# A change to a kernel

A Trainium2 kernel in raw Bass. Each change is traced through the code before it is run; then its result is given, and at the end why.

## The inputs

The reference program's inputs, by name, type and shape:

~~~text
x: float32 [32, 128, 128]
ctx_2048: float32 [32, 128, 256]
itok_Bx1_68_817: int32 [32, 1]
g_xattn: float32 [1]
g_ffn: float32 [1]
L0_xattn_b: float32 [128]
L0_ffn_wi: float32 [512, 128]
L0_ffn_bi: float32 [512]
L0_ffn_wo: float32 [128, 512]
L0_ffn_bo: float32 [128]
L0_ffn_lora_A: float32 [8, 16, 128]
L0_ffn_lora_B: float32 [8, 512, 16]
L0_ffn_gate_w: float32 [8, 128]
L0_ffn_gate_b: float32 [8]
~~~

## The kernel

This version passes the check below. Parts that the changes do not touch are left out, as marked.

~~~python
from contextlib import ExitStack
import concourse.bass as bass
from concourse import mybir
ALU = mybir.AluOpType
ACT = mybir.ActivationFunctionType
AX = mybir.AxisListType
F32 = mybir.dt.float32
F32R = mybir.dt.float32r
BF16 = mybir.dt.bfloat16
I32 = mybir.dt.int32
MASK = -1.0e12
EPS = 1.0e-5
QPART = [0, 0, 1, 1, 0, 2]
KPART = [0, 1, 0, 1, 2, 0]
TERM_STEP = 15
BIAS_ROW = 120
MAX_ROW = 125
PARTS = 3
def flamingo(nc, x, ctx, seq_len, g_xattn, g_ffn, b, wi, bi, wo, bo, lora_a, lora_b, gate_w, gate_b, out):
    B, S, D = x.shape
    H = 16
    DH = D // H
    F = wi.shape[0]
    E, R, _ = lora_a.shape
    FC = F // 128
    PAIRS = B // 2
    QUADS = B // 4
    SLOTS = 3
    CH = 4
    G = 4
    GT = 4
    GROUPS = B // GT
    UW = E * R + E
    STACK_DMAS = 11
    es = ExitStack()
    with es:
        def sb(name, shape, dt):
            return es.enter_context(nc.sbuf_tensor(name, shape, dt))
        def psum(name, shape, dt):
            return es.enter_context(nc.psum_tensor(name, shape, dt))
        def sem(name):
            return es.enter_context(nc.semaphore(name))
        X = sb("X", [128, B, D], F32)
        V = sb("V", [128, B, D], F32)
# ... lines 45 to 83 left out
        V_SPENT = 3 * FC + 1
        wi_in = V[:, 0:FC, :]
        wo_in = V[:, FC:2 * FC, :].rearrange("p c d -> p (c d)")
        b_in = V[:, 2 * FC:3 * FC, :].rearrange("p c (e r) -> p c e r", e=E)
        a_in = V[:, 3 * FC, :]
        gw_in = sb("gw_in", [E, D], F32)
        wiT = sb("wiT", [128, FC, 128], F32)
        woT = sb("woT", [128, FC, 128], F32)
        bT = sb("bT", [128, FC, 128], F32)
        wi_part = sb("wi_part", [128, 2, FC, 128], F32R)
        b_part = sb("b_part", [128, 2, FC, 128], F32R)
        agT = sb("agT", [128, UW], F32)
        bi_col = sb("bi_col", [128, FC], F32)
        nbi_col = sb("nbi_col", [128, FC], F32)
        bi_wide = sb("bi_wide", [128, FC, 128], F32)
        bo_rows = sb("bo_rows", [128, D], F32)
        shift = sb("shift", [128, D], F32)
        gb_rows = sb("gb_rows", [128, E], F32)
        first = sb("first", [128, E], F32)
        stats2 = sb("stats2", [128, GT, 6], F32)
        mv2 = sb("mv2", [128, GT, 2], F32)
        veps2 = sb("veps2", [128, GT], F32)
        rstd2 = sb("rstd2", [128, GT], F32)
        nmean2 = sb("nmean2", [128, GT], F32)
        lg = sb("lg", [128, GT, E], F32)
        lmax = sb("lmax", [128, GT], F32)
        lsh = sb("lsh", [128, GT, E], F32)
        lexp = sb("lexp", [128, GT, E], F32)
        lsum = sb("lsum", [128, GT], F32)
        score = sb("score", [128, GT, E], F32)
        top = sb("top", [128, 2, GT], F32)
        tie = sb("tie", [128, GT, E], F32)
        key = sb("key", [128, GT], F32)
        hot = sb("hot", [128, 2, GT, E], F32)
        hot_diff = sb("hot_diff", [128, GT, E], F32)
        gate = sb("gate", [128, 2, GT], F32)
        lent = ExitStack()
        stack = lent.enter_context(nc.sbuf_tensor("stack", [128, SLOTS, H, 1024], BF16))
        lent.close()
        xhat2 = sb("xhat2", [128, GT, D], F32)
        xT = sb("xT", [128, 2, 512], F32)
        x_part = sb("x_part", [128, 2, 2, 512], F32R)
        u = sb("u", [128, 2, GT, E, R], F32)
        u_part = sb("u_part", [128, 2, 2, 512], F32R)
        h1 = sb("h1", [128, 2, 512], F32)
        hsum = sb("hsum", [128, FC, 512], F32)
        base = sb("base", [128, GT, D], F32)
        res = sb("res", [128, 2, GT, D], F32)
        bank = [psum(f"bank{i}", [128, 512], F32) for i in range(7)]
        bank_max = psum("bank_max", [128, 1024], BF16)
        sc1 = bank[0:2]
        sc2 = bank[2:4]
        o_acc, qk_t, o_t = bank[4:7]
        bank_out = bank_max[:, :].bitcast(F32)
        s_x = [sem(f"s_x{i}") for i in range(QUADS)]
        s_v = [sem(f"s_v{i}") for i in range(QUADS)]
        s_k = [sem(f"s_k{i}") for i in range(2)]
        s_seq = sem("s_seq")
        s_b = sem("s_b")
        s_gates = sem("s_gates")
        s_w = sem("s_w")
        s_pool_const = sem("s_pool_const")
        s_dve_const = sem("s_dve_const")
        s_bias = sem("s_bias")
        s_line = sem("s_line")
        s_zero = [sem(f"s_zero{i}") for i in range(SLOTS)]
        s_fixed = [sem(f"s_fixed{i}") for i in range(SLOTS)]
        s_tanh = sem("s_tanh")
        s_wT = sem("s_wT")
        s_wTc = sem("s_wTc")
        s_shift = sem("s_shift")
        s_stat = sem("s_stat")
        s_var = sem("s_var")
        s_scale = sem("s_scale")
# ... lines 158 to 172 left out
        s_mTc = sem("s_mTc")
        s_sc2 = sem("s_sc2")
        s_exp = sem("s_exp")
        s_vpad = sem("s_vpad")
        s_pv = sem("s_pv")
        s_oc = sem("s_oc")
        s_oT = sem("s_oT")
        s_norm = sem("s_norm")
        s_stat2 = sem("s_stat2")
        s_pow2 = sem("s_pow2")
        s_xh2 = sem("s_xh2")
        s_xT = sem("s_xT")
        s_xTc = sem("s_xTc")
        s_ug = sem("s_ug")
        s_gate = sem("s_gate")
        s_gexp = sem("s_gexp")
        s_u = sem("s_u")
        s_uT = sem("s_uT")
        s_uTc = sem("s_uTc")
        s_w_lo = sem("s_w_lo")
        s_x_hi = sem("s_x_hi")
        s_x_lo = sem("s_x_lo")
        s_u_lo = sem("s_u_lo")
        s_a = sem("s_a")
        s_h1 = sem("s_h1")
        s_d = sem("s_d")
        s_hs = sem("s_hs")
        s_o = sem("s_o")
        s_fin = sem("s_fin")
        s_out = [sem("s_out0"), sem("s_out1")]
        LEAD = 4
        BATCHES = [(0, 4), (4, 8), (8, 16), (16, 24), (24, B)]
        NNORM = 5
        NMS = 4
        NST2 = 10
        NGATE = 21
        NFIN = 2 * GT
        POOL_CONSTS = 10
        words = stack[:, :, :, :].bitcast(F32)
        def pair_cols(t, p):
            return t[:, (p // 2) % 2, :, 256 * (p % 2):256 * (p % 2) + 256]
        def halves(t):
            return t[:, :].rearrange("p (s c) -> p s c", s=2)
        def v_window(n, c, g):
            at = (c * G + g) * 32
            return vpad[:, n % 2, at:at + 32]
        def v_column(c):
            return (DH + 1) * c if c < CH - 1 else 0
        def chunk_bank(i):
            return bank[i % 3]
        def bank_cols(t):
            return t[:, :].rearrange("p (j k) -> p j k", j=G)
        block = es.enter_context(nc.Block())
        @block.sync
        def _(sp):
            ctx_t = ctx.rearrange("b s d -> s b d")
            x_t = x.rearrange("b s d -> s b d")
            def load_k(Q):
                if Q >= 2:
                    sp.wait_ge(s_kperm, 2 * (Q - 1))
                sp.dma_start(kin[:, Q % 2, :, :], ctx_t[:, 4 * Q:4 * Q + 4, 0:D]).then_inc(s_k[Q % 2], 16)
            def load_x(Q):
                sp.dma_start(X[:, 4 * Q:4 * Q + 4, :], x_t[:, 4 * Q:4 * Q + 4, :]).then_inc(s_x[Q], 16)
            def load_v(Q):
                sp.dma_start(V[:, 4 * Q:4 * Q + 4, :], ctx_t[:, 4 * Q:4 * Q + 4, D:2 * D]).then_inc(s_v[Q], 16)
            def rows_of_ones(s):
                sp.wait_ge(s_zero[s], 4)
                sp.dma_start(stack[BIAS_ROW:BIAS_ROW + PARTS, s, :, 0:512],
                             onesb[0:PARTS, None, :].to_broadcast([PARTS, H, 512])).then_inc(s_fixed[s], 16)
                sp.dma_start(stack[MAX_ROW:MAX_ROW + PARTS, s, :, 512:1024],
                             onesb[0:PARTS, None, :].to_broadcast([PARTS, H, 512])).then_inc(s_fixed[s], 16)
            def rows(s, r, lo, hi):
                return stack[r:r + TERM_STEP * (DH - 1) + 1:TERM_STEP, s, :, lo:hi]
            def bias_to_stack(Q):
                if Q >= SLOTS:
                    sp.wait_ge(s_sc2, 4 * CH * (Q - SLOTS + 1))
                sp.dma_start(stack[BIAS_ROW:BIAS_ROW + PARTS, Q % SLOTS, :, 512:1024],
                             bias_line[:, None, 512 * Q:512 * Q + 512].to_broadcast([PARTS, H, 512])
                             ).then_inc(s_stack[Q % SLOTS], 16)
            def part_to_stack(Q, i, products=range(len(QPART))):
                s, t = Q % SLOTS, Q % 2
                sp.wait_ge((s_t1, s_t2, s_t3)[i], 2 * (Q + 1))
                for r in products:
                    if QPART[r] == i and KPART[r] == i:
                        sp.dma_start(rows(s, r, 0, 1024),
                                     part[i][:, t, :, :].rearrange("p s c -> p (s c)")).then_inc(s_stack[s], 16)
                    elif QPART[r] == i:
                        sp.dma_start(rows(s, r, 0, 512), part[i][:, t, 0, :]).then_inc(s_stack[s], 16)
                    elif KPART[r] == i:
                        sp.dma_start(rows(s, r, 512, 1024), part[i][:, t, 1, :]).then_inc(s_stack[s], 16)
            def max_to_stack(p):
                sp.wait_ge(s_mTc, p + 1)
                c0 = 256 * (p % 2)
                sp.dma_start(stack[MAX_ROW:MAX_ROW + PARTS, (p // 2) % SLOTS, :, c0:c0 + 256],
                             max_rows[:, p % 2, :]).then_inc(s_maxrow[p % 4], 16)
            def load_weights():
                sp.wait_ge(s_vpad, 2 * CH + 2 * V_SPENT)
                sp.dma_start(wi_in[:, :, :], wi.rearrange("(c p) d -> p c d", p=128)).then_inc(s_w, 16)
                sp.dma_start(wo_in[:, :], wo).then_inc(s_w, 16)
                for c in range(FC):
                    sp.dma_start(b_in[:, c, :, :],
                                 lora_b[:, c * 128:(c + 1) * 128, :].rearrange("e p r -> p e r")).then_inc(s_w, 16)
                sp.dma_start(a_in[:, :], lora_a.rearrange("e r d -> (e r) d")).then_inc(s_w, 16)
                sp.dma_start(gw_in[:, :], gate_w).then_inc(s_w, 16)
                with nc.allow_non_contiguous_dma(reason="512 biases to columns, once"):
                    sp.dma_start(bi_col[:, :], bi.rearrange("(c p) -> p c", p=128)).then_inc(s_w, 16)
                sp.dma_start(bo_rows[:, :], bo.rearrange("(o k) -> o k", o=1).to_broadcast([128, D])).then_inc(s_w, 16)
                sp.dma_start(gb_rows[:, :], gate_b.rearrange("(o k) -> o k", o=1).to_broadcast([128, E])).then_inc(s_w, 16)
            load_x(0)
            load_k(0)
            load_x(1)
            load_k(1)
            sp.dma_start(b_rows[:, :], b.rearrange("(o k) -> o k", o=1).to_broadcast([B, S])).then_inc(s_b, 16)
            for Q in range(2, QUADS):
                load_x(Q)
# ... lines 288 to 301 left out
            for q in range(PAIRS + 1):
                Q = q // 2 + 1
# ... lines 304 to 318 left out
                if q == 9:
                    load_weights()
            for g in range(GROUPS):
                sp.wait_ge(s_fin, NFIN * (g + 1))
                sp.dma_start(out.rearrange("b s d -> s b d")[:, GT * g:GT * g + GT, :],
                             res[:, g % 2, :, :]).then_inc(s_out[g % 2], 16)
            sp.wait_ge(s_out[0], 16 * (GROUPS // 2))
            sp.wait_ge(s_out[1], 16 * (GROUPS // 2))
        @block.gpsimd
        def _(pool):
# ... lines 329 to 333 left out
            for m in (ident, identb):
                pool.affine_select(out=m[:, :], in_=m[:, :], compare_op=ALU.not_equal, fill=1.0, base=0,
                                   pattern=[[-1, 128]], channel_multiplier=1).then_inc(s_pool_const, 1)
            pool.memset(half_neg[:, :], -0.5).then_inc(s_pool_const, 1)
            pool.iota(key_id[:, :], pattern=[[1, S]], base=0, channel_multiplier=0,
                      allow_small_or_imprecise_dtypes=True).then_inc(s_pool_const, 1)
            pool.iota(first[:, :], pattern=[[-1, E]], base=E, channel_multiplier=0,
                      allow_small_or_imprecise_dtypes=True).then_inc(s_pool_const, 1)
            def ones_beside_v():
                pool.memset(vpad[:, :, :], 0.0).then_inc(s_pool_const, 1)
                pool.wait_ge(s_pool_const, POOL_CONSTS)
                for s in range(2):
                    for c in range(CH):
                        for g in range(G):
                            at = (c * G + g) * 32 + v_column(c) + DH
                            last = pool.memset(vpad[:, s, at:at + 1], 1.0)
                        last.then_inc(s_vpad, 1)
            def perm(t):
                return t.rearrange("p b (h d) -> p b d h", h=H)
            def rsqrt(k):
                lo, hi = BATCHES[k]
                pool.wait_ge(s_var, k + 1)
                if k == 0:
                    pool.wait_ge(s_pool_const, 7)
                pool.tensor_tensor(rstd[:, lo:hi], veps[:, lo:hi], half_neg[:, lo:hi], ALU.pow).then_inc(s_pow, 1)
            def permute_k(p):
                pool.wait_ge(s_k[(p // 2) % 2], 16 * (p // 4 + 1))
                if p >= 2:
                    pool.wait_ge(s_qkT, p - 1)
                pool.tensor_copy(kperm[:, p % 2, :, :].rearrange("p b (d h) -> p b d h", h=H),
                                 perm(kin[:, (p // 2) % 2, 2 * (p % 2):2 * (p % 2) + 2, :])).then_inc(s_kperm, 1)
            def normalise(p):
                batch = [2 * p < hi for lo, hi in BATCHES].index(True)
                pool.wait_ge(s_scale, 2 * (batch + 1))
                if p >= 2:
                    pool.wait_ge(s_qkT, p - 1)
                for i in range(2):
                    pool.tensor_scalar(xhat[:, p % 2, i, :].rearrange("p (d h) -> p d h", h=H),
                                       X[:, 2 * p + i, :].rearrange("p (h d) -> p d h", h=H),
                                       qmul[:, 2 * p + i:2 * p + i + 1], qadd[:, 2 * p + i:2 * p + i + 1],
                                       ALU.mult, ALU.add).then_inc(s_xhat, 1)
            def place_v(n):
                if n % 4 == 0:
                    pool.wait_ge(s_v[n // 4], 16)
                if n >= 2:
                    pool.wait_ge(s_pv, CH * (n - 1))
                else:
                    pool.wait_ge(s_vpad, 2 * CH)
                v = V[:, n, :].rearrange("p (c g d) -> p c g d", c=CH, g=G)
# ... lines 383 to 387 left out
            def first_rest(p):
                pool.wait_ge(s_full, p - LEAD + 1)
                pool.wait_ge(s_t2, p)
                pool.wait_ge(s_t3, p)
                pool.tensor_tensor(halves(rest), halves(full), pair_cols(part[0], p), ALU.subtract).then_inc(s_rest, 1)
            def third_part(p):
                pool.wait_ge(s_t2, p + 1)
                pool.tensor_tensor(pair_cols(part[2], p), halves(rest), pair_cols(part[1], p),
                                   ALU.subtract).then_inc(s_t3, 1)
# ... lines 397 to 400 left out
                normalise(p)
            ones_beside_v()
            rsqrt(2)
            for q in range(PAIRS + 3):
                if q + 4 < PAIRS:
                    if q in (4, 8):
                        rsqrt(2 + q // 4)
                    permute_k(q + 4)
                if 0 <= 2 * q - 3 < B:
                    place_v(2 * q - 3)
                if q + 4 < PAIRS:
                    normalise(q + 4)
                if LEAD <= q + 3 < PAIRS:
                    first_rest(q + 3)
                if 0 <= 2 * q - 2 < B:
                    place_v(2 * q - 2)
                if LEAD <= q + 3 < PAIRS:
                    third_part(q + 3)
            for whole, parts, ready in ((wiT, wi_part, 2), (bT, b_part, 5)):
                pool.wait_ge(s_wTc, ready)
                pool.tensor_tensor(parts[:, 1, :, :], whole[:, :, :], parts[:, 0, :, :], ALU.subtract).then_inc(s_w_lo, 1)
            for g in range(-1, GROUPS):
                if g + 1 < GROUPS:
                    pool.wait_ge(s_stat2, NST2 * (g + 1) + 9)
                    pool.tensor_tensor(rstd2[:, :], veps2[:, :], half_neg[:, 0:GT], ALU.pow).then_inc(s_pow2, 1)
                if g >= 0:
                    pool.wait_ge(s_x_hi, g + 1)
                    pool.tensor_tensor(x_part[:, g % 2, 1, :], xT[:, g % 2, :], x_part[:, g % 2, 0, :],
                                       ALU.subtract).then_inc(s_x_lo, 1)
        @block.scalar
        def _(act):
            act.dma_start(seq_row[:, :], seq_len.rearrange("b o -> o b").to_broadcast([128, B])).then_inc(s_seq, 16)
            act.dma_start(seq_col[:, :], seq_len).then_inc(s_seq, 16)
            act.dma_start(gates[:, 0:1], g_xattn.rearrange("(o k) -> o k", o=1).to_broadcast([128, 1])).then_inc(s_gates, 16)
            act.dma_start(gates[:, 1:2], g_ffn.rearrange("(o k) -> o k", o=1).to_broadcast([128, 1])).then_inc(s_gates, 16)
            def zero(s, quarter):
                dst = words[:, s, H // 4 * quarter:H // 4 * (quarter + 1), :]
                act.activation(dst, zeros[:, 0:1, None].to_broadcast([128, H // 4, 512]), ACT.Copy).then_inc(s_zero[s], 1)
            def copy_weights(i):
                dst = (wiT, woT, bT)[i][:, :, :].rearrange("p c f -> p (c f)") if i < 3 else agT[:, :]
                act.wait_ge(s_wT, i + 1)
                act.activation(dst, qk_t[:, 0:dst.shape[1]], ACT.Copy).then_inc(s_wTc, 1)
                if i in (0, 2):
                    hi = (wi_part, None, b_part)[i][:, 0, :, :].rearrange("p c f -> p (c f)")
                    act.activation(hi, qk_t[:, :], ACT.Copy).then_inc(s_wTc, 1)
            def first_part(p):
                act.wait_ge(s_qkT, p + 1)
                if p >= 4:
                    old = p // 2 - 2
                    act.wait_ge(s_stack[old % SLOTS], 16 * STACK_DMAS * (old // SLOTS + 1))
                act.activation(pair_cols(part[0], p), halves(qk_t), ACT.Copy).then_inc(s_t1, 1)
            def float_copy(p):
                act.wait_ge(s_rest, p)
                act.activation(full[:, :], qk_t[:, :], ACT.Copy).then_inc(s_full, 1)
            def second_part(p):
                act.wait_ge(s_rest, p + 1)
                act.activation(pair_cols(part[1], p), halves(rest), ACT.Copy).then_inc(s_t2, 1)
            def exps(n, c):
                i = CH * n + c
                act.wait_ge(s_sc2, i + 1)
                if i >= 4:
                    act.wait_ge(s_pv, i - 3)
                act.activation(probs[:, i % 4, :], sc2[i % 2][:, :], ACT.Exp).then_inc(s_exp, 1)
            def copy_o(n):
                act.wait_ge(s_pv, CH * (n + 1))
                if n >= 2:
                    act.wait_ge(s_oT, n - 1)
                act.activation(o_rows[:, n % 2, :], o_acc[:, 0:256], ACT.Copy).then_inc(s_oc, 1)
            def copy_max(p):
                act.wait_ge(s_mT, p + 1)
                if p >= 2:
                    act.wait_ge(s_maxrow[(p - 2) % 4], 16 * ((p - 2) // 4 + 1))
                act.activation(max_rows[:, p % 2, :], bank_max[0:PARTS * H, 0:256], ACT.Copy).then_inc(s_mTc, 1)
# ... lines 474 to 485 left out
            for q in range(PAIRS + 3):
                for i in range(2):
                    n = 2 * (q - 2) + i
                    for c in range(CH):
# ... lines 490 to 493 left out
                        if i == 0:
# ... lines 495 to 500 left out
                            if c == 3 and 0 <= q - (PAIRS - 3) < 4:
                                copy_weights(q - (PAIRS - 3))
                        else:
                            if c == 2 and LEAD <= q + 3 < PAIRS:
                                second_part(q + 3)
            def normalise(g):
                act.wait_ge(s_stat2, NST2 * (g + 1))
                act.wait_ge(s_pow2, g + 1)
                if g >= 1:
                    act.wait_ge(s_xT, g)
                for t in range(GT):
                    act.activation(xhat2[:, t, :], X[:, GT * g + t, :], ACT.Identity, bias=nmean2[:, t:t + 1],
                                   scale=rstd2[:, t:t + 1]).then_inc(s_xh2, 1)
            def copy_xT(g):
                act.wait_ge(s_xT, g + 1)
                if g >= 2:
                    act.wait_ge(s_d, FC * (g - 1))
                act.activation(xT[:, g % 2, :], qk_t[:, :], ACT.Copy).then_inc(s_xTc, 1)
                act.activation(x_part[:, g % 2, 0, :], qk_t[:, :], ACT.Copy).then_inc(s_x_hi, 1)
            def gate_exp(g):
                act.wait_ge(s_gate, NGATE * g + 4)
                act.activation(lexp[:, :, :], lsh[:, :, :], ACT.Exp).then_inc(s_gexp, 1)
            def copy_uT(g):
                for i, src in enumerate((qk_t, o_t)):
                    act.wait_ge(s_uT, 2 * g + i + 1)
                    if g >= 1:
                        act.wait_ge(s_d, FC * g)
                    act.activation(u_part[:, i, 0, :], src[:, :], ACT.Copy).then_inc(s_uTc, 1)
            def relu(g, c):
                i = FC * g + c
                act.wait_ge(s_a, i + 1)
                if i >= 2:
                    act.wait_ge(s_hs, i - 1)
                act.activation(h1[:, i % 2, :], chunk_bank(i)[:, :], ACT.Relu,
                               bias=bi_col[:, c:c + 1]).then_inc(s_h1, 1)
            for g in range(-2, GROUPS):
                if 0 <= g + 1 < GROUPS:
                    copy_xT(g + 1)
                if g >= 0:
                    relu(g, 0)
                    relu(g, 1)
                if 0 <= g + 1 < GROUPS:
                    gate_exp(g + 1)
                if g >= 0:
                    relu(g, 2)
                    relu(g, 3)
                if 0 <= g + 2 < GROUPS:
                    normalise(g + 2)
                if 0 <= g + 1 < GROUPS:
                    copy_uT(g + 1)
        @block.tensor
        def _(pe):
            pe.wait_ge(s_pool_const, 6)
            def transpose_weights(k):
                if k == 0:
                    pe.wait_ge(s_w, 16 * 11)
                    pe.wait_ge(s_full, PAIRS - LEAD)
                else:
                    pe.wait_ge(s_wTc, (2, 3, 5, 6)[k - 1])
                if k == 3:
                    pe.transpose(qk_t[:, 0:128], a_in[:, :], ident[:, :])
                    mm = pe.transpose(qk_t[:, 128:UW], gw_in[:, :], ident[0:E, 0:E])
                elif k == 4:
                    pe.wait_ge(s_shift, 2)
                    for c in range(FC):
                        mm = pe.matmul(qk_t[:, 0:D], bi_wide[:, c, :], woT[:, c, :], start=(c == 0), stop=(c == FC - 1))
                else:
                    for c in range(FC):
                        src = (wi_in[:, c, :], wo_in[:, c * 128:(c + 1) * 128],
                               b_in[:, c, :, :].rearrange("p e r -> p (e r)"))[k]
                        mm = pe.transpose(qk_t[:, c * 128:(c + 1) * 128], src, ident[:, :])
                mm.then_inc(s_wT, 1)
            def transpose_k(p):
                pe.wait_ge(s_kperm, p + 1)
                if p > LEAD:
                    pe.wait_ge(s_full, p - LEAD)
                elif p >= 1:
                    pe.wait_ge(s_rest, p)
                for i in range(2):
                    pe.transpose(qk_t[:, 256 + i * 128:256 + (i + 1) * 128], kperm[:, p % 2, i, :], ident[:, :])
            def transpose_q(p):
                pe.wait_ge(s_xhat, 2 * (p + 1))
                for i in range(2):
                    mm = pe.transpose(qk_t[:, i * 128:(i + 1) * 128], xhat[:, p % 2, i, :], ident[:, :])
                mm.then_inc(s_qkT, 1)
# ... lines 586 to 599 left out
            def transpose_max(p):
                pe.wait_ge(s_msplit, NMS * (p + 1))
                if p >= 1:
                    pe.wait_ge(s_mTc, p)
                for i in range(2):
                    mm = pe.transpose(bank_max[0:PARTS * H, i * 128:(i + 1) * 128],
                                      max_part[:, p % 2, i, :, :].rearrange("p t h -> p (t h)"), identb[:, :])
                mm.then_inc(s_mT, 1)
            def pass2(n, c):
                i, p, s = CH * n + c, n // 2, (n // 4) % SLOTS
                if c == 0 and n % 2 == 0:
                    pe.wait_ge(s_maxrow[p % 4], 16 * (p // 4 + 1))
                if i >= 2:
                    pe.wait_ge(s_exp, i - 1)
                q0 = (n % 4) * 128
                for j in range(G):
                    h = c * G + j
                    mm = pe.matmul(sc2[i % 2][:, j * 128:(j + 1) * 128], stack[:, s, h, 512 + q0:640 + q0],
                                   stack[:, s, h, q0:q0 + 128], start=True, stop=True)
                mm.then_inc(s_sc2, 1)
            def weigh_v(n, c):
# ... lines 621 to 625 left out
                pe.wait_ge(s_exp, i + 1)
                c0 = 128 if c == CH - 1 else 0
                for j in range(G):
                    mm = pe.matmul(o_acc[32 * j:32 * j + 32, c0:c0 + 128], v_window(n, c, j),
# ... lines 630 to 632 left out
            def transpose_o(n):
                pe.wait_ge(s_oc, n + 1)
                if n >= 1:
                    pe.wait_ge(s_norm, NNORM * (n - 1) + 4)
                for i in range(2):
                    mm = pe.transpose(o_t[:, i * 128:(i + 1) * 128], o_rows[:, n % 2, i * 128:(i + 1) * 128], ident[:, :])
                mm.then_inc(s_oT, 1)
            def behind(j):
                if 0 <= j < CH * B:
                    weigh_v(j // CH, j % CH)
# ... lines 643 to 668 left out
            def transpose_x(g):
                pe.wait_ge(s_xh2, GT * (g + 1))
                if g >= 1:
                    pe.wait_ge(s_u_lo, 2 * g - 1)
                for t in range(GT):
                    mm = pe.transpose(qk_t[:, t * 128:(t + 1) * 128], xhat2[:, t, :], ident[:, :])
                mm.then_inc(s_xT, 1)
            def lora_and_gates(g):
                pe.wait_ge(s_xTc, g + 1)
                if g >= 1:
                    pe.wait_ge(s_u, 4 * g)
                for t in range(GT):
                    c0 = (t % 2) * UW
                    mm = pe.matmul(bank[3 + t // 2][:, c0:c0 + UW], xT[:, g % 2, t * 128:(t + 1) * 128], agT[:, :],
                                   start=True, stop=True)
                mm.then_inc(s_ug, 1)
            def transpose_u(g):
                for i, dst in enumerate((qk_t, o_t)):
                    pe.wait_ge(s_u, 4 * g + 2 * (i + 1))
                    if i == 0:
                        pe.wait_ge(s_x_hi, g + 1)
                    elif g >= 1:
                        pe.wait_ge(s_u_lo, 2 * g)
                    for t in range(GT):
                        mm = pe.transpose(dst[:, t * 128:(t + 1) * 128],
                                          u[:, i, t, :, :].rearrange("p e r -> p (e r)"), ident[:, :])
                    mm.then_inc(s_uT, 1)
            def three(dst, w, v, start, stop, closed=False):
                for k, (a, b) in enumerate(((0, 0), (0, 1), (1, 0))):
                    mm = pe.matmul(dst, w[a], v[b], start=(start and k == 0), stop=(closed or (stop and k == 2)),
                                   skip_group_check=closed)
                return mm
            def first_expert(g, c):
                i = FC * g + c
                if c == 0:
                    pe.wait_ge(s_x_lo, g + 1)
                if i >= 3:
                    pe.wait_ge(s_hs, i - 2)
                three(chunk_bank(i)[:, :], [wi_part[:, k, c, :] for k in range(2)],
                      [x_part[:, g % 2, k, :] for k in range(2)], True, False)
                if c == 0:
                    pe.wait_ge(s_u_lo, 2 * g + 1)
                three(chunk_bank(i)[:, :], [b_part[:, k, c, :] for k in range(2)],
                      [u_part[:, 0, k, :] for k in range(2)], False, True).then_inc(s_a, 1)
            def second_expert(g, c):
                i = FC * g + c
                if c == 0:
                    pe.wait_ge(s_u_lo, 2 * g + 2)
                pe.wait_ge(s_h1, i + 1)
                three(chunk_bank(i)[:, :], [b_part[:, k, c, :] for k in range(2)],
                      [u_part[:, 1, k, :] for k in range(2)], False, True, closed=True).then_inc(s_d, 1)
            def out_weights(g):
                pe.wait_ge(s_hs, FC * (g + 1))
                if g >= 1:
                    pe.wait_ge(s_fin, NFIN * g)
                for t in range(GT):
                    for c in range(FC):
                        mm = pe.matmul(bank_out[:, t * 128:(t + 1) * 128], hsum[:, c, t * 128:(t + 1) * 128], woT[:, c, :],
                                       start=(c == 0), stop=(c == FC - 1))
                mm.then_inc(s_o, 1)
            pe.wait_ge(s_norm, NNORM * B)
            pe.wait_ge(s_shift, 3)
            pe.wait_ge(s_w_lo, 2)
            for g in range(-1, GROUPS):
                if g + 1 < GROUPS:
                    transpose_x(g + 1)
                if g >= 0:
                    first_expert(g, 0)
                    first_expert(g, 1)
                if g + 1 < GROUPS:
                    lora_and_gates(g + 1)
                if g >= 0:
# ... lines 741 to 745 left out
                    second_expert(g, 3)
                if g + 1 < GROUPS:
                    transpose_u(g + 1)
                if g >= 0:
                    out_weights(g)
        @block.vector
        def _(dve):
            def zero(s, quarter):
                dve.memset(words[:, s, H // 4 * quarter:H // 4 * (quarter + 1), :], 0.0).then_inc(s_zero[s], 1)
            def stats1(Q):
                dve.wait_ge(s_x[Q], 16)
                for n in range(4 * Q, 4 * Q + 4):
                    dve.bn_stats(stats[:, n, :], X[:, n, :]).then_inc(s_stat, 1)
                for k in range(4):
                    dve.wait_ge(s_stat, 8 * Q + k + 1)
                    dve.bn_aggr(mv[:, 4 * Q + k, :], stats[:, 4 * Q + k, :]).then_inc(s_stat, 1)
            def stats_of(n):
                if n % 4 == 0:
                    dve.wait_ge(s_x[n // 4], 16)
                dve.bn_stats(stats[:, n, :], X[:, n, :]).then_inc(s_stat, 1)
                dve.wait_ge(s_stat, 2 * n + 1)
                dve.bn_aggr(mv[:, n, :], stats[:, n, :]).then_inc(s_stat, 1)
            def variances1(k):
                lo, hi = BATCHES[k]
                dve.wait_ge(s_stat, 2 * hi)
                dve.tensor_scalar(veps[:, lo:hi], mv[:, lo:hi, 1], EPS, None, ALU.add).then_inc(s_var, 1)
            def scales1(k):
                lo, hi = BATCHES[k]
                dve.wait_ge(s_pow, k + 1)
                dve.wait_ge(s_dve_const, 1)
                dve.tensor_tensor(qmul[:, lo:hi], rstd[:, lo:hi], qscale[:, lo:hi], ALU.mult).then_inc(s_scale, 1)
                dve.wait_ge(s_scale, 2 * k + 1)
                dve.scalar_tensor_tensor(out=qadd[:, lo:hi], in0=mv[:, lo:hi, 0], scalar=-1.0, in1=qmul[:, lo:hi],
                                         op0=ALU.mult, op1=ALU.mult).then_inc(s_scale, 1)
            def first_rest(p):
                dve.wait_ge(s_t1, p + 1)
                if p >= 1:
                    dve.wait_ge(s_t2, p)
                    dve.wait_ge(s_t3, p)
                dve.tensor_tensor(halves(rest), halves(qk_t), pair_cols(part[0], p), ALU.subtract).then_inc(s_rest, 1)
            def third_part(p):
                dve.wait_ge(s_t2, p + 1)
                dve.tensor_tensor(pair_cols(part[2], p), halves(rest), pair_cols(part[1], p),
                                  ALU.subtract).then_inc(s_t3, 1)
# ... lines 790 to 794 left out
            dve.tensor_scalar(qscale[:, :], seq_row[:, :], 0.0, float(DH) ** -0.5, ALU.is_gt,
                              ALU.mult).then_inc(s_dve_const, 1)
            stats1(1)
            scales1(0)
# ... lines 799 to 803 left out
            dve.tensor_scalar(mask_rows[:, :], key_id[:, :], seq_colf[:, 0:1], MASK, ALU.is_ge,
                              ALU.mult).then_inc(s_bias, 1)
            dve.wait_ge(s_bias, 2)
            dve.tensor_tensor(bias_rows[:, :], mask_rows[:, :], b_rows[:, :], ALU.add).then_inc(s_bias, 1)
            dve.wait_ge(s_bias, 3)
            dve.tensor_copy(bias_part[:, 0, :], bias_rows[:, :]).then_inc(s_bias, 1)
# ... lines 810 to 825 left out
            def row_max(n, c):
                i, p = CH * n + c, n // 2
                dve.wait_ge(s_sc1, i + 1)
                dve.tensor_reduce(negmax[:, p % 2, n % 2, c * G:(c + 1) * G], bank_cols(sc1[i % 2]), AX.X, ALU.max,
                                  negate=True).then_inc(s_max, 1)
            def split_max(p, step):
# ... lines 832 to 842 left out
                elif step == 2:
                    dve.wait_ge(s_msplit, o + 2)
                    dve.tensor_copy(dst[:, :, 1, :], max_rest[:, :, :]).then_inc(s_msplit, 1)
                else:
                    dve.wait_ge(s_msplit, o + 3)
                    dve.tensor_tensor(dst[:, :, 2, :], max_rest[:, :, :], dst[:, :, 1, :],
                                      ALU.subtract).then_inc(s_msplit, 1)
            def add_attention(n, step):
# ... lines 851 to 862 left out
                elif step == 2:
                    dve.wait_ge(s_norm, o + 2)
                    dve.tensor_tensor(on[:, 0:C3, :, :], sums[:, :, :, 0:DH],
                                      rs[:, 0:C3, :, None].to_broadcast([128, C3, G, DH]), ALU.mult).then_inc(s_norm, 1)
                    dve.tensor_tensor(on[:, C3, :, :], z[:, :, 0:DH],
                                      rs[:, C3, :, None].to_broadcast([128, G, DH]), ALU.mult).then_inc(s_norm, 1)
                else:
                    if n == 0:
                        dve.wait_ge(s_tanh, 1)
                    dve.wait_ge(s_norm, o + 4)
                    dve.scalar_tensor_tensor(out=X[:, n, :], in0=on.rearrange("p c g d -> p (c g d)"),
                                             scalar=tanh_g[:, 0:1], in1=X[:, n, :], op0=ALU.mult,
                                             op1=ALU.add).then_inc(s_norm, 1)
            for q in range(PAIRS + 3):
                for i in range(2):
                    m, n = 2 * q + i, 2 * (q - 2) + i
                    for c in range(CH):
# ... lines 880 to 890 left out
                        elif c < 3 and 0 <= o < B:
                            if c == 0:
                                add_attention(o, 0)
                                add_attention(o, 1)
                            else:
                                add_attention(o, c + 1)
                        if i == 1 and c == 3 and 0 <= q < PAIRS:
# ... lines 898 to 902 left out
                    if q == PAIRS - 3 and i == 1:
                        dve.wait_ge(s_w, 16 * 11)
                        dve.tensor_scalar(nbi_col[:, :], bi_col[:, :], -1.0, None, ALU.mult).then_inc(s_shift, 1)
                        dve.tensor_copy(bi_wide[:, :, :],
                                        bi_col[:, :, None].to_broadcast([128, FC, 128])).then_inc(s_shift, 1)
                if q in (3, 7):
                    variances1(3 + q // 4)
            dve.wait_ge(s_wT, 5)
            dve.scalar_tensor_tensor(out=shift[:, :], in0=bo_rows[:, :], scalar=2.0, in1=qk_t[:, 0:D],
                                     op0=ALU.mult, op1=ALU.add).then_inc(s_shift, 1)
            def stats2_of(g):
                o = NST2 * g
                if g >= 1:
                    dve.wait_ge(s_xh2, GT * g)
                for t in range(GT):
                    dve.bn_stats(stats2[:, t, :], X[:, GT * g + t, :]).then_inc(s_stat2, 1)
                for t in range(GT):
                    dve.wait_ge(s_stat2, o + t + 1)
                    dve.bn_aggr(mv2[:, t, :], stats2[:, t, :]).then_inc(s_stat2, 1)
                dve.wait_ge(s_stat2, o + 8)
                dve.tensor_scalar(veps2[:, :], mv2[:, :, 1], EPS, None, ALU.add).then_inc(s_stat2, 1)
            def shifts2(g):
                dve.wait_ge(s_pow2, g + 1)
                dve.scalar_tensor_tensor(out=nmean2[:, :], in0=mv2[:, :, 0], scalar=-1.0, in1=rstd2[:, :],
                                         op0=ALU.mult, op1=ALU.mult).then_inc(s_stat2, 1)
            def wide(t):
                return t[:, :, None].to_broadcast([128, GT, E])
            steps = [0]
            def gate_step(ins):
                steps[0] += 1
                ins.then_inc(s_gate, 1)
            def last_step():
                dve.wait_ge(s_gate, steps[0])
            def gates_shift(g):
                dve.wait_ge(s_ug, g + 1)
                for i in range(2):
                    src = bank[3 + i][:, 0:2 * UW].rearrange("p (t w) -> p t w", t=2)[:, :, E * R:UW]
                    gate_step(dve.tensor_tensor(lg[:, 2 * i:2 * i + 2, :], src,
                                                gb_rows[:, None, :].to_broadcast([128, 2, E]), ALU.add))
                last_step()
                gate_step(dve.tensor_reduce(lmax[:, :], lg[:, :, :], AX.X, ALU.max))
                last_step()
                if g >= 1:
                    dve.wait_ge(s_gexp, g)
                gate_step(dve.tensor_tensor(lsh[:, :, :], lg[:, :, :], wide(lmax), ALU.subtract))
            def gates_pick(g):
                dve.wait_ge(s_gexp, g + 1)
                gate_step(dve.tensor_reduce(lsum[:, :], lexp[:, :, :], AX.X, ALU.add))
                last_step()
                gate_step(dve.reciprocal(lmax[:, :], lsum[:, :]))
                last_step()
                gate_step(dve.tensor_tensor(score[:, :, :], lexp[:, :, :], wide(lmax), ALU.mult))
                for i in range(2):
                    last_step()
                    gate_step(dve.tensor_reduce(top[:, i, :], score[:, :, :], AX.X, ALU.max))
                    last_step()
                    gate_step(dve.tensor_tensor(tie[:, :, :], score[:, :, :], wide(top[:, i, :]), ALU.is_equal))
                    last_step()
                    gate_step(dve.tensor_tensor(lg[:, :, :], tie[:, :, :],
                                                first[:, None, :].to_broadcast([128, GT, E]), ALU.mult))
                    last_step()
                    gate_step(dve.tensor_reduce(key[:, :], lg[:, :, :], AX.X, ALU.max))
                    last_step()
                    gate_step(dve.tensor_tensor(hot[:, i, :, :], lg[:, :, :], wide(key), ALU.is_equal))
                    if i == 0:
                        last_step()
                        gate_step(dve.scalar_tensor_tensor(
                            out=score[:, :, :].rearrange("p t e -> p (t e)"),
                            in0=hot[:, 0, :, :].rearrange("p t e -> p (t e)"), scalar=-2.0,
                            in1=score[:, :, :].rearrange("p t e -> p (t e)"), op0=ALU.mult, op1=ALU.add))
                gate_step(dve.tensor_tensor(lsum[:, :], top[:, 0, :], top[:, 1, :], ALU.add))
                last_step()
                gate_step(dve.tensor_tensor(hot_diff[:, :, :], hot[:, 1, :, :], hot[:, 0, :, :], ALU.subtract))
                gate_step(dve.tensor_scalar(gate[:, g % 2, :], lsum[:, :], tanh_g[:, 1:2], None, ALU.mult))
            def mask_u(g):
                last_step()
                if g >= 1:
                    dve.wait_ge(s_uT, 2 * g)
                for k, m in enumerate((hot[:, 0, :, :], hot_diff[:, :, :])):
                    for i in range(2):
                        for_tiles = bank[3 + i][:, 0:2 * UW].rearrange("p (t w) -> p t w", t=2)[:, :, 0:E * R]
                        dve.tensor_tensor(u[:, k, 2 * i:2 * i + 2, :, :],
                                          for_tiles.rearrange("p t (e r) -> p t e r", e=E),
                                          m[:, 2 * i:2 * i + 2, :, None].to_broadcast([128, 2, E, R]),
                                          ALU.mult).then_inc(s_u, 1)
            def sum_experts(g, c):
                i = FC * g + c
                dve.wait_ge(s_d, i + 1)
                dve.scalar_tensor_tensor(out=hsum[:, c, :], in0=chunk_bank(i)[:, :], scalar=nbi_col[:, c:c + 1],
                                         in1=h1[:, i % 2, :], op0=ALU.max, op1=ALU.add).then_inc(s_hs, 1)
            def u_low(g):
                for k, src in enumerate((qk_t, o_t)):
                    dve.wait_ge(s_uTc, 2 * g + k + 1)
                    dve.tensor_tensor(u_part[:, k, 1, :], src[:, :], u_part[:, k, 0, :],
                                      ALU.subtract).then_inc(s_u_lo, 1)
            def finish(g):
                o = NFIN * g
                if g >= 2:
                    dve.wait_ge(s_out[g % 2], 16 * (g // 2))
                for t in range(GT):
                    dve.scalar_tensor_tensor(out=base[:, t, :], in0=shift[:, :], scalar=gate[:, g % 2, t:t + 1],
                                             in1=X[:, GT * g + t, :], op0=ALU.mult, op1=ALU.add).then_inc(s_fin, 1)
                dve.wait_ge(s_o, g + 1)
                for t in range(GT):
                    dve.wait_ge(s_fin, o + t + 1)
                    dve.scalar_tensor_tensor(out=res[:, g % 2, t, :], in0=bank_out[:, t * 128:(t + 1) * 128],
                                             scalar=gate[:, g % 2, t:t + 1], in1=base[:, t, :], op0=ALU.mult,
                                             op1=ALU.add).then_inc(s_fin, 1)
            dve.wait_ge(s_norm, NNORM * B)
            for g in range(-2, GROUPS):
                if g + 2 < GROUPS:
                    stats2_of(g + 2)
                if 0 <= g + 1 < GROUPS:
                    gates_shift(g + 1)
                if g >= 0:
                    sum_experts(g, 0)
                if 0 <= g + 1 < GROUPS:
                    gates_pick(g + 1)
                if g + 2 < GROUPS:
                    shifts2(g + 2)
                if g >= 0:
                    sum_experts(g, 1)
                if 0 <= g + 1 < GROUPS:
                    mask_u(g + 1)
                if g >= 0:
                    sum_experts(g, 2)
                    sum_experts(g, 3)
                if 0 <= g + 1 < GROUPS:
                    u_low(g + 1)
                if g >= 0:
                    finish(g)
_INS = ["x", "ctx_2048", "itok_Bx1_68_817", "g_xattn", "g_ffn", "L0_xattn_b", "L0_ffn_wi", "L0_ffn_bi", "L0_ffn_wo",
        "L0_ffn_bo", "L0_ffn_lora_A", "L0_ffn_lora_B", "L0_ffn_gate_w", "L0_ffn_gate_b"]
def kernel(**inputs):
    import numpy as _np
    import concourse.bacc as _bacc
    from concourse import mybir as _mybir
    from concourse.bass_utils import run_bass_kernel_spmd as _run
    nc = _bacc.Bacc("TRN2", target_bir_lowering=False, num_devices=1)
    arrays, args = {}, []
    for name in _INS:
        a = _np.ascontiguousarray(inputs[name])
        arrays[f"in_{name}_dram"] = a
        args.append(nc.dram_tensor(f"in_{name}_dram", a.shape, _mybir.dt.from_np(a.dtype), kind="ExternalInput").ap())
    shape = inputs["x"].shape
    args.append(nc.dram_tensor("out_0_dram", shape, _mybir.dt.float32, kind="ExternalOutput").ap())
    flamingo(nc, *args)
    r = _run(nc, [arrays], core_ids=[0])
    return r.results[0]["out_0_dram"]
~~~

## The check

Each version is built for the chip and then run in the instruction-level simulator with its race detector on. The run must end, and the outputs must be finite and agree with the reference within bounds. A version can fail by a data race, a semaphore race, a deadlock, NaN or inf, wrong values, a read of memory that it has not written, or a refusal by the build. The simulator fills memory that was never written with NaN and refuses most reads of bytes that still belong to an earlier tile. The race detector takes semaphore waits and drains, with what follows from them, as order. Queue order serves between TensorE's matmuls and transposes, except in the row-tile case below; on another engine it does not order a compute instruction's write after an earlier compute instruction's read, whatever the distance. It also counts as data races, when nothing orders them, two engines on one PSUM bank and 32-partition quadrant, reads included; two matmuls from different row tiles of one tiling mode into one bank and quadrant; and two Pool instructions in which different Q7 cores both read or both write the same 16 partitions, the cores being counted from each operand's start partition. A wait on an engine's compute instruction covers its earlier compute instructions. Most reads of SBUF or PSUM bytes last written under another tensor's name are refused, padding included.

## Change 1, to the kernel above

~~~diff
--- before.py
+++ after.py
@@ -125,7 +125,7 @@
         x_part = sb("x_part", [128, 2, 2, 512], F32R)
         u = sb("u", [128, 2, GT, E, R], F32)
         u_part = sb("u_part", [128, 2, 2, 512], F32R)
-        h1 = sb("h1", [128, 2, 512], F32)
+        h1 = sb("h1", [128, FC, 512], F32)
         hsum = sb("hsum", [128, FC, 512], F32)
         base = sb("base", [128, GT, D], F32)
         res = sb("res", [128, 2, GT, D], F32)
@@ -199,6 +199,8 @@
         s_hs = sem("s_hs")
         s_o = sem("s_o")
         s_fin = sem("s_fin")
+        s_gated = sem("s_gated")
+        s_base = sem("s_base")
         s_out = [sem("s_out0"), sem("s_out1")]
         LEAD = 4
         BATCHES = [(0, 4), (4, 8), (8, 16), (16, 24), (24, B)]
@@ -206,7 +208,7 @@
         NMS = 4
         NST2 = 10
         NGATE = 21
-        NFIN = 2 * GT
+        NFIN = GT
         POOL_CONSTS = 10
         words = stack[:, :, :, :].bitcast(F32)
         def pair_cols(t, p):
@@ -427,6 +429,16 @@
                     pool.wait_ge(s_x_hi, g + 1)
                     pool.tensor_tensor(x_part[:, g % 2, 1, :], xT[:, g % 2, :], x_part[:, g % 2, 0, :],
                                        ALU.subtract).then_inc(s_x_lo, 1)
+                    pool.wait_ge(s_gate, NGATE * (g + 1))
+                    if g == 0:
+                        pool.wait_ge(s_shift, 3)
+                    else:
+                        pool.wait_ge(s_fin, NFIN * g)
+                    pool.tensor_tensor(base[:, :, :], gate[:, g % 2, :, None].to_broadcast([128, GT, D]),
+                                       shift[:, None, :].to_broadcast([128, GT, D]), ALU.mult).then_inc(s_gated, 1)
+                    pool.wait_ge(s_gated, g + 1)
+                    pool.tensor_tensor(base[:, :, :], base[:, :, :], X[:, GT * g:GT * (g + 1), :],
+                                       ALU.add).then_inc(s_base, 1)
         @block.scalar
         def _(act):
             act.dma_start(seq_row[:, :], seq_len.rearrange("b o -> o b").to_broadcast([128, B])).then_inc(s_seq, 16)
@@ -529,9 +541,9 @@
             def relu(g, c):
                 i = FC * g + c
                 act.wait_ge(s_a, i + 1)
-                if i >= 2:
-                    act.wait_ge(s_hs, i - 1)
-                act.activation(h1[:, i % 2, :], chunk_bank(i)[:, :], ACT.Relu,
+                if g >= 1:
+                    act.wait_ge(s_hs, i - FC + 1)
+                act.activation(h1[:, c, :], chunk_bank(i)[:, :], ACT.Relu,
                                bias=bi_col[:, c:c + 1]).then_inc(s_h1, 1)
             for g in range(-2, GROUPS):
                 if 0 <= g + 1 < GROUPS:
@@ -945,34 +957,38 @@
                 if g >= 1:
                     dve.wait_ge(s_gexp, g)
                 gate_step(dve.tensor_tensor(lsh[:, :, :], lg[:, :, :], wide(lmax), ALU.subtract))
-            def gates_pick(g):
+            def gates_score(g):
                 dve.wait_ge(s_gexp, g + 1)
                 gate_step(dve.tensor_reduce(lsum[:, :], lexp[:, :, :], AX.X, ALU.add))
                 last_step()
                 gate_step(dve.reciprocal(lmax[:, :], lsum[:, :]))
                 last_step()
                 gate_step(dve.tensor_tensor(score[:, :, :], lexp[:, :, :], wide(lmax), ALU.mult))
-                for i in range(2):
-                    last_step()
-                    gate_step(dve.tensor_reduce(top[:, i, :], score[:, :, :], AX.X, ALU.max))
-                    last_step()
-                    gate_step(dve.tensor_tensor(tie[:, :, :], score[:, :, :], wide(top[:, i, :]), ALU.is_equal))
-                    last_step()
-                    gate_step(dve.tensor_tensor(lg[:, :, :], tie[:, :, :],
-                                                first[:, None, :].to_broadcast([128, GT, E]), ALU.mult))
-                    last_step()
-                    gate_step(dve.tensor_reduce(key[:, :], lg[:, :, :], AX.X, ALU.max))
-                    last_step()
-                    gate_step(dve.tensor_tensor(hot[:, i, :, :], lg[:, :, :], wide(key), ALU.is_equal))
-                    if i == 0:
-                        last_step()
-                        gate_step(dve.scalar_tensor_tensor(
-                            out=score[:, :, :].rearrange("p t e -> p (t e)"),
-                            in0=hot[:, 0, :, :].rearrange("p t e -> p (t e)"), scalar=-2.0,
-                            in1=score[:, :, :].rearrange("p t e -> p (t e)"), op0=ALU.mult, op1=ALU.add))
+            def gates_top(i):
+                last_step()
+                gate_step(dve.tensor_reduce(top[:, i, :], score[:, :, :], AX.X, ALU.max))
+                last_step()
+                gate_step(dve.tensor_tensor(tie[:, :, :], score[:, :, :], wide(top[:, i, :]), ALU.is_equal))
+            def gates_pick(i):
+                last_step()
+                gate_step(dve.tensor_tensor(lg[:, :, :], tie[:, :, :],
+                                            first[:, None, :].to_broadcast([128, GT, E]), ALU.mult))
+                last_step()
+                gate_step(dve.tensor_reduce(key[:, :], lg[:, :, :], AX.X, ALU.max))
+                last_step()
+                gate_step(dve.tensor_tensor(hot[:, i, :, :], lg[:, :, :], wide(key), ALU.is_equal))
+            def gates_drop():
+                last_step()
+                gate_step(dve.scalar_tensor_tensor(
+                    out=score[:, :, :].rearrange("p t e -> p (t e)"),
+                    in0=hot[:, 0, :, :].rearrange("p t e -> p (t e)"), scalar=-2.0,
+                    in1=score[:, :, :].rearrange("p t e -> p (t e)"), op0=ALU.mult, op1=ALU.add))
+            def gates_end(g):
                 gate_step(dve.tensor_tensor(lsum[:, :], top[:, 0, :], top[:, 1, :], ALU.add))
                 last_step()
                 gate_step(dve.tensor_tensor(hot_diff[:, :, :], hot[:, 1, :, :], hot[:, 0, :, :], ALU.subtract))
+                if g >= 2:
+                    dve.wait_ge(s_base, g - 1)
                 gate_step(dve.tensor_scalar(gate[:, g % 2, :], lsum[:, :], tanh_g[:, 1:2], None, ALU.mult))
             def mask_u(g):
                 last_step()
@@ -989,45 +1005,50 @@
                 i = FC * g + c
                 dve.wait_ge(s_d, i + 1)
                 dve.scalar_tensor_tensor(out=hsum[:, c, :], in0=chunk_bank(i)[:, :], scalar=nbi_col[:, c:c + 1],
-                                         in1=h1[:, i % 2, :], op0=ALU.max, op1=ALU.add).then_inc(s_hs, 1)
+                                         in1=h1[:, c, :], op0=ALU.max, op1=ALU.add).then_inc(s_hs, 1)
             def u_low(g):
                 for k, src in enumerate((qk_t, o_t)):
                     dve.wait_ge(s_uTc, 2 * g + k + 1)
                     dve.tensor_tensor(u_part[:, k, 1, :], src[:, :], u_part[:, k, 0, :],
                                       ALU.subtract).then_inc(s_u_lo, 1)
             def finish(g):
-                o = NFIN * g
+                dve.wait_ge(s_base, g + 1)
                 if g >= 2:
                     dve.wait_ge(s_out[g % 2], 16 * (g // 2))
-                for t in range(GT):
-                    dve.scalar_tensor_tensor(out=base[:, t, :], in0=shift[:, :], scalar=gate[:, g % 2, t:t + 1],
-                                             in1=X[:, GT * g + t, :], op0=ALU.mult, op1=ALU.add).then_inc(s_fin, 1)
                 dve.wait_ge(s_o, g + 1)
                 for t in range(GT):
-                    dve.wait_ge(s_fin, o + t + 1)
                     dve.scalar_tensor_tensor(out=res[:, g % 2, t, :], in0=bank_out[:, t * 128:(t + 1) * 128],
                                              scalar=gate[:, g % 2, t:t + 1], in1=base[:, t, :], op0=ALU.mult,
                                              op1=ALU.add).then_inc(s_fin, 1)
             dve.wait_ge(s_norm, NNORM * B)
             for g in range(-2, GROUPS):
+                ahead = 0 <= g + 1 < GROUPS
+                if ahead:
+                    gates_shift(g + 1)
                 if g + 2 < GROUPS:
                     stats2_of(g + 2)
-                if 0 <= g + 1 < GROUPS:
-                    gates_shift(g + 1)
                 if g >= 0:
                     sum_experts(g, 0)
-                if 0 <= g + 1 < GROUPS:
-                    gates_pick(g + 1)
+                if ahead:
+                    gates_score(g + 1)
+                    gates_top(0)
+                if g >= 0:
+                    sum_experts(g, 1)
+                if ahead:
+                    gates_pick(0)
+                    gates_drop()
+                    gates_top(1)
                 if g + 2 < GROUPS:
                     shifts2(g + 2)
                 if g >= 0:
-                    sum_experts(g, 1)
-                if 0 <= g + 1 < GROUPS:
+                    sum_experts(g, 2)
+                if ahead:
+                    gates_pick(1)
+                    gates_end(g + 1)
                     mask_u(g + 1)
                 if g >= 0:
-                    sum_experts(g, 2)
                     sum_experts(g, 3)
-                if 0 <= g + 1 < GROUPS:
+                if ahead:
                     u_low(g + 1)
                 if g >= 0:
                     finish(g)
~~~

### Trace

1. The diff, hunk by hunk.
 - `h1` grows from 2 to FC slots of 512 fp32.
 - `s_gated` and `s_base` are new.
 - `NFIN` goes from 2*GT to GT.
 - Pool's tail computes `base` for group g in two `tensor_tensor` instructions, reading `gate`, `shift` and `X`.
 - `relu` writes `h1[:, c, :]` and waits `s_hs >= i-FC+1` only for g >= 1.
 - `gates_pick` is split into score, top, pick, drop and end; the last gains a wait on `s_base`.
 - `sum_experts` reads slot c.
 - `finish` loses its `base` instructions and gains the `s_base` wait.
 - The Vector loop is reordered: `gates_shift` comes before `stats2_of`, and gate pieces lie between the `sum_experts` calls.

2. Space and aliasing. `stack` is 3*16*1024*2 = 98304 bytes per partition, and the tensors after `lent.close()` reuse it. With E*R = 128 (a_in is one 128-row block), they take 2048+4096+8192+4096+8192+8192+8192+2048+4096 = 49152 bytes. The new 4096 stay inside the lent range. Does Pool write `base` while `stack` is still in use? Its wait `s_gate >= 21` is met by Vector work after `dve.wait_ge(s_norm, NNORM * B)`, so all attention has ended. `h1` slots 2 and 3 are first written after `s_a`, which TensorE gives after its own `s_norm` wait. Each slot is written by ScalarE before `sum_experts` reads it.

3. Gate count. Shift gives 2+1+1 = 4, score 3 (7), top 2 (9), pick 3 (12), drop 1 (13), top 2 (15), pick 3 (18), end 3 (21). `NGATE = 21` holds, and `gate_exp` still waits for 21g+4. The step that writes `gate` is the 21st, so Pool's `NGATE * (g + 1)` covers exactly `gate` of group g, and also the Vector engine's earlier instructions.

4. Gate buffers across the split. Each of top, pick and drop opens with `last_step()`, so `score`, `tie`, `lg`, `key` and `hot` are ordered although other work lies between. `gates_end` starts without one: it writes `lsum`, whose last reader is the reciprocal, already covered, and reads `top[1]`, waited for in step 15. Its next line waits before reading `hot[1]`. The next group's `gates_shift` overwrites `lg`, whose last reader (step 18) is covered by the `last_step` in `mask_u`. The early rewrite of `lmax` in score follows the `s_gexp` wait, itself behind step 4 that read `lmax`. No gap.

5. `gate` double buffer. The writer for group g must follow Pool's read for g-2. For g = 2 the wait is `s_base >= 1`, which is group 0; for g = 7 it is 6, group 5. The reads by `finish(g-2)` come before several `last_step` waits on later Vector instructions. `finish(g)` reads `gate` written before the `last_step` of `mask_u(g)`. Both hold.

6. `base` on Pool. Group 0 waits `s_shift >= 3`, the increment of the instruction that writes `shift`. Group g >= 1 waits `s_fin >= 4g`, all four reads in `finish(g-1)`. The second instruction reads what the first wrote, behind `s_gated >= g+1`. `X` was last written before the `s_norm` wait. Operands are fp32 SBUF tensors starting at partition 0, of shape [128, 4, 128], some with broadcast steps; no PSUM is involved, which the Trainium skill forbids Pool. Each core keeps its own 16 partitions. In-place reading and writing use identical elements. Product then sum gives the former value up to rounding.

7. `finish` and `NFIN`. Four increments per group now. Group 0 ends at 4, group 3 at 16, group 7 at 32. SP waits 4(g+1), `out_weights(g)` waits 4g before overwriting `bank_out`, and Pool waits 4g. The removed `s_fin >= o+t+1` guarded Vector's own `base` write; `s_base >= g+1` replaces it. The `s_out` wait for `res` remains.

8. `h1` reuse. `relu(1,0)`, i = 4, waits `s_hs >= 1`, the read of slot 0 by `sum_experts(0,0)`. `relu(3,2)`, i = 14, waits 11, which is sum index 10, slot 2. `relu(7,3)`, i = 31, waits 28, index 27. Could the weaker wait expose a PSUM bank? Bank i%3 is rewritten by `first_expert` only after `s_hs >= i-2`, and relu waits on `s_a`; Vector reads the bank after `s_d`, itself behind `s_h1`. Closed.

9. Vector order against deadlock. At g = -2: `stats2_of(0)` and `shifts2(0)`, with Pool's g = -1 pow. At g = -1: `gates_shift(0)` needs `s_ug >= 1`, from x transposed after `normalise(0)`, already available; then `stats2_of(1)` gives stat2 19 for Pool's g = 0 pow, and `shifts2(1)` needs pow2 2. Pool then waits for gate 21, which comes after that.
 At g = 0: `gates_shift(1)` needs `lora_and_gates(1)`, behind `first_expert(0,0)` and `(0,1)`. The former needs `s_x_lo` 1 (Pool's g = 0, before its gate wait) and `u_low(0)` from the previous trip. `shifts2(2)` needs Pool's g = 1 pow, behind base(0), which needs only gate 21 and shift 3. `gates_end(1)` then releases base(1), which also needs `finish(0)`, and that needs only base(0).
 At g = 3: `gates_shift(4)` needs `first_expert(3,1)`, i = 13, with `s_hs >= 11`, from `sum_experts(2,2)`, past. `shifts2(5)` needs Pool trip 4, behind base(3): gate 84 and fin 12, both from trip 2. `gates_end(4)` needs base(2), also released.
 At g = 7 nothing is ahead; `finish(7)` needs base(7), from gate 168 in trip 6 and fin 28 in `finish(6)`.

10. ScalarE and TensorE cross waits. `gate_exp(g+1)` lies after `relu(g,1)`, whose `s_a` precedes the lora matmul. `mask_u(g+1)` now follows `sum_experts(g,2)`, but `transpose_u(g+1)` follows `second_expert(g,3)` anyway. TensorE lines 741 to 745 are left out; they are unchanged, and the sums keep order 0 to 3. The waits on TensorE that Vector can release early, for `s_hs` 4g+1, come from `sum_experts(g,0)`, still before score.

11. Statistics. `mv2` is rewritten behind `s_stat2 >= o+t+1`, which includes the tenth step of the former group; `stats2_of` waits for `s_xh2`, so Pool's `rstd2` write follows ScalarE's reads. `nmean2` is written after the same wait. The move does not weaken these.

12. Forecast. No fault was found. The riskiest new access is Pool's overwrite of the single `base` buffer against Vector's reads, closed by `pool.wait_ge(s_fin, NFIN * g)`; the rewrite of `gate` is closed by `dve.wait_ge(s_base, g - 1)`. The remaining doubt is the unseen TensorE order. The version should pass.

Verdict before the run: it passes the check (chance of passing: 94 in 100).

### Result

The version passed the check.

## Why change 1 passed

A near version deadlocked:

~~~text
DeadlockException: Deadlock detected!
simulate(): machine quiescent with 19 timeline(s) still parked — deadlock:
  core 0 I-1365: parked on SemWait { wait: SyncWait { sync_type: semaphore, id: 167, ant_name: Some("s_stat2"), wait_mode: sem_ge_imm, wait_value: Some(20), wait_reg: None }, receive_overhead_ns: 4 }
  core 0 I-266: parked on SemWait { wait: SyncWait { sync_type: semaphore, id: 187, ant_name: Some("s_fin"), wait_mode: sem_ge_imm, wait_value: Some(4), wait_reg: None }, receive_overhead_ns: 0 }
[cut]
~~~

From that version to this one:

~~~diff
--- before.py
+++ after.py
@@ -1026,4 +1026,6 @@
                 if ahead:
                     gates_shift(g + 1)
+                if g + 2 < GROUPS:
+                    stats2_of(g + 2)
                 if g >= 0:
                     sum_experts(g, 0)
@@ -1037,4 +1039,6 @@
                     gates_drop()
                     gates_top(1)
+                if g + 2 < GROUPS:
+                    shifts2(g + 2)
                 if g >= 0:
                     sum_experts(g, 2)
@@ -1047,7 +1051,4 @@
                 if ahead:
                     u_low(g + 1)
-                if g + 2 < GROUPS:
-                    stats2_of(g + 2)
-                    shifts2(g + 2)
                 if g >= 0:
                     finish(g)
~~~

It holds because the printed queue orders contain no cycle. ScalarE's order is the tightest point. In its trip g = -1 it issues `normalise(1)` before `copy_uT(0)`, and `normalise` opens with `act.wait_ge(s_stat2, NST2 * (g + 1))`, here 20. The twentieth increment is the one from `shifts2(1)` on VectorE. VectorE's `u_low(0)` waits for `s_uTc`, which `copy_uT(0)` raises.

In the near version, `stats2_of(g + 2)` and `shifts2(g + 2)` stood after `u_low(g + 1)`. VectorE waited for `copy_uT(0)`, which sat behind `normalise(1)`, which waited for `shifts2(1)`, which sat behind `u_low(0)`. The message shows the wait for `s_stat2` 20, likely ScalarE's. The wait for `s_fin` 4 is likely SP's first store, a consequence. The VectorE wait is not in the printed part.

This version issues `stats2_of(1)` after `gates_shift(0)` and before `gates_score(0)`, and `shifts2(1)` before `gates_pick(1)`, both ahead of `u_low(0)`. Pool's `rstd2` for group 1 needs `s_stat2` 19 and precedes Pool's wait for `s_gate` 21, so `shifts2(1)` is not held by `base`. The deciding rule comes from the code: each engine's block issues in order, and a wait holds everything behind it.

On a chip. No chip run of this version is shown, and a pass in the simulator leaves that open.

The trace in hindsight. The forecast was right. Step 9 decided it: it followed VectorE's trips against Pool and placed `shifts2(1)` ahead of the wait for gate 21. It never set ScalarE's `normalise(1)` before `copy_uT(0)` against `u_low(0)`, the cycle that stopped the near version, and step 10 left that pair out too.

Step 9 is false in "`finish(0)`, and that needs only base(0)": `finish` also has `dve.wait_ge(s_o, g + 1)`, so it needs `out_weights(0)`.

Step 10 rested on left-out TensorE lines for the later experts; the pass settles that doubt for the simulator.

To carry over. When work is reordered on one engine around a software pipeline, check each moved producer against the other engines' issue order in the prologue trips: whatever it feeds may stand in front of the instruction that its own engine waits for next.
